# A change to a kernel

A Trainium2 kernel in raw Bass. Each change is traced through the code before it is run; then its result is given, and at the end why.

## The inputs

From the reference program:

~~~python
kernel_name = 'mk_flamingo_gated_d2_seqx_r8_1b5a06'
~~~

The reference program's inputs, by name, type and shape:

~~~text
x: float32 [8, 128, 512]
ctx_4096: float32 [8, 128, 512]
itok_BxS2_0_2047: int32 [8, 128]
g_xattn: float32 [2]
g_ffn: float32 [2]
L0_ffn_gate: float32 [8, 16]
L0_ffn_kernel: float32 [512, 512]
L0_ffn_bias: float32 [512]
L0_ffn_lora_A: float32 [16, 32, 512]
L0_ffn_lora_B: float32 [16, 512, 32]
L0_ffn_lora_A_shared: float32 [32, 512]
L0_ffn_lora_B_shared: float32 [512, 32]
L1_xattn_Wq: float32 [512, 512]
L1_xattn_Wk: float32 [512, 128]
L1_xattn_Wv: float32 [512, 128]
L1_xattn_Wo: float32 [512, 512]
L1_ffn_W_base: float32 [512, 512]
L1_ffn_b_base: float32 [512]
L1_ffn_W_gate: float32 [8, 512]
L1_ffn_W_thr: float32 [1, 512]
L1_ffn_b_thr: float32 [1]
L1_ffn_A: float32 [8, 16, 512]
L1_ffn_B: float32 [8, 512, 16]
~~~

## The kernel

This version passes the check below. Parts that the changes do not touch are left out, as marked.

~~~python
from contextlib import ExitStack
import concourse.bass as bass
import numpy as np
from concourse import mybir
ALU = mybir.AluOpType
ACT = mybir.ActivationFunctionType
AX = mybir.AxisListType
F32 = mybir.dt.float32
F32R = mybir.dt.float32r
I32 = mybir.dt.int32
P = 128
B = 8
D = 512
KC = D // P
SLOTS = 4
GROUPS = B // SLOTS
NL, R0 = 16, 32
H, G, DH = 32, 8, 16
REP = H // G
E, R1 = 8, 16
ER = E * R1
HGW = ER + E + 2
EPS = 1e-5
ROPE_THETA = 10000.0
BANKS = 8
class PsumRing:
    def __init__(self, setup, loop):
        self.place, self.before, self.count = {}, {}, [0] * BANKS
        self.end_of_setup = self.assign(setup, False)
        before = list(self.count)
        self.end_of_loop = self.assign(loop, True)
        self.per = [a - b for a, b in zip(self.count, before)]
# ... lines 33 to 48 left out
    def bank(self, name):
        return self.place[name][0]
    def nth(self, name, it):
        b, n, in_loop = self.place[name]
        return it * self.per[b] + n if in_loop else n
def setup_uses():
    u = [("GREP",)] + [("AEFF", c) for c in range(KC)] + [("LBT", c) for c in range(KC)]
    u += [("BEFF", h) for h in range(GROUPS)]
    u += [("AST",), ("BST",)] + [("AGT", c) for c in range(KC)] + [("MBT",)] + [("WBT", c) for c in range(KC)]
    return u
def loop_uses():
    u = [("CT", s) for s in range(SLOTS)]
    for s in range(SLOTS + 1):
        if s < SLOTS:
            u.append(("XT0", s))
        if s:
            u.append(("SIM", s - 1))
    u += [("CTX0", 0), ("CTX0", 1), ("KV", 0), ("CTX0", 2), ("CTX0", 3), ("KV", 1), ("XT1", 0), ("XT1", 1), ("KV", 2),
          ("AX", 0), ("FFN0", 0), ("XT1", 2), ("FFN0", 1), ("XT1", 3), ("KV", 3), ("AX", 1), ("FFN0", 2), ("XT2", 0),
          ("FFN0", 3), ("XT2", 1), ("Q", 0)]
    for s in range(SLOTS + 1):
        if s >= 2:
            u += [("UT", s - 2, 0), ("UT", s - 2, 1)]
        if s < SLOTS:
            u += [("KT", s)] + ([("Q", 1)] if s == 0 else []) + [("QN", s)]
        if s >= 2:
            u.append(("CNT", s - 2))
        if s == SLOTS:
            u.append(("XT3", 0))
        if s:
            u.append(("MT", s - 1))
        if s < SLOTS:
            u += [("QT", s, gp) for gp in range(G // 2)]
        if s >= 2:
            u.append(("WO", s - 2))
        if 0 < s < SLOTS - 1:
            u.append(("Q", s + 1))
        if s == SLOTS:
            u += [("HG", 0), ("BASE", 0), ("XT3", 1)]
        for g in range(G):
            if s:
                u.append(("S2", s - 1, g))
            if s < SLOTS:
                u.append(("S1", s, g))
            if s and g == 5:
                u.append(("PV", s - 1, 0))
        if s + 2 < SLOTS:
            u.append(("XT2", s + 2))
        if s:
            u.append(("PV", s - 1, 1))
    u += [("HG", 1), ("BASE", 1), ("UT", 3, 0), ("UT", 3, 1), ("XT3", 2), ("CNT", 3), ("HG", 2), ("BASE", 2),
          ("WO", 3), ("HWT", 0), ("HWT", 1), ("FREE", 0), ("FREE", 1), ("XT3", 3), ("HG", 3), ("BASE", 3), ("HWT", 2),
          ("HWT", 3), ("FREE", 2), ("FREE", 3)]
    return u
HT_ORDER = ([("XT1", 0), ("XT1", 1), ("XT1", 2), ("XT1", 3), ("XT2", 0), ("XT2", 1), ("XT2", 2), ("XT2", 3)]
            + [("CNT", 0), ("CNT", 1), ("CNT", 2), ("XT3", 0), ("XT3", 1), ("XT3", 2), ("CNT", 3), ("XT3", 3)])
HT_SIDE = {("XT1", 0): 0, ("XT1", 1): 1, ("XT1", 2): 0, ("XT1", 3): 1, ("XT2", 0): 0, ("XT2", 1): 1, ("XT2", 2): 1,
# ... lines 106 to 108 left out
GATE_STEPS = 11
def build(nc, x, ctx, pos, g_xattn, g_ffn, gate, w0, bias0, lora_a, lora_b, lora_as, lora_bs,
          wq, wk, wv, wo, w_base, b_base, w_gate, w_thr, b_thr, moe_a, moe_b, out):
    ring = PsumRing(setup_uses(), loop_uses())
    with ExitStack() as stack:
        def sb(name, shape, dt=F32):
            return stack.enter_context(nc.sbuf_tensor(name, [P] + shape, dt))
        def sem(name):
            return stack.enter_context(nc.semaphore(name))
# ... lines 118 to 120 left out
        mask_g = sb("mask_g", [2])
# ... lines 122 to 149 left out
        X = sb("X", [SLOTS, D])
        XB = sb("XB", [SLOTS, D])
        C = sb("C", [SLOTS, D])
        V1 = sb("V1", [SLOTS, G, 32])
        KO = sb("KO", [SLOTS, G * DH])
        XN = sb("XN", [2, D])
        HT = sb("HT", [2, KC, 2, P], F32R)
        KT1 = sb("KT1", [2, 2, G * DH])
        KS = sb("KS", [G // 2, 2, 2, 32])
        QN = sb("QN", [2, REP * P], F32R)
        sel_q = sb("sel_q", [G // 2, 6, 32], F32R)
        PR = sb("PR", [SLOTS, P])
        QT = sb("QT", [2, G // 2, REP * P], F32R)
        KBD = sb("KBD", [2, G // 2, 2, P], F32R)
        NM = sb("NM", [REP, G])
        NMHL = sb("NMHL", [REP, 2 * G])
        MT = sb("MT", [REP * P], F32R)
        PT = sb("PT", [G, REP * P])
        CU = sb("CU", [2, REP * P])
        RS = sb("RS", [2, REP, REP])
        AXT = sb("AXT", [2, 2, P], F32R)
        HWT = sb("HWT", [2, 2, P], F32R)
# ... lines 172 to 182 left out
        QO = XB[:, 1]
# ... lines 184 to 194 left out
        psum = [stack.enter_context(nc.psum_tensor(f"bank{n}", [P, 512], F32)) for n in range(BANKS)]
# ... lines 196 to 213 left out
        ct_ready, xt0_ready, max0_ready, exp0_done, sum0_inv, p0_ready = (
            sem(n) for n in ("ct_ready", "xt0_ready", "max0_ready", "exp0_done", "sum0_inv", "p0_ready"))
# ... lines 216 to 227 left out
        def filled_at(name, it=0):
            return filled[ring.bank(name)], ring.nth(name, it) + 1
        def drained(name, it=0):
# ... lines 231 to 266 left out
        def pair_n(p, it):
            return it * (SLOTS // 2) + (p + 1)
        def ln_n(layer, s, it):
            return it * 4 * SLOTS + (layer * SLOTS + s + 1)
        def ht_n(name, it):
            return it * len(HT_ORDER) + (HT_ORDER.index(name) + 1)
        def xb3_n(s, it):
            return it * SLOTS + (XB3_ORDER.index(s) + 1)
        def slot_n(s, it):
            return it * SLOTS + (s + 1)
# ... lines 277 to 309 left out
            def store_group(it):
                for s in range(SLOTS):
                    sp.wait_ge(resid_done, ln_n(3, s, it))
                    sp.dma_start(out[it * SLOTS + s], XB[:, s]).then_inc(out_stored[s], 16)
# ... lines 314 to 359 left out
            def ln_scale(layer, s, it):
                pool.wait_ge(ln_var, ln_n(layer, s, it))
                pool.tensor_tensor(ve[:, s % 2], mv[:, s % 2, 1:2], eps_t[:], ALU.add).then_inc(ln_eps, 1)
                pool.wait_ge(ln_eps, ln_n(layer, s, it))
                pool.tensor_tensor(rstd[:, s % 2], ve[:, s % 2], half_neg[:], ALU.pow).then_inc(ln_rstd, 1)
# ... lines 365 to 372 left out
            def rotate(dst, a, b, done):
                pool.tensor_tensor(dst[0], a[0], b[1], ALU.add).then_inc(done, 1)
                pool.tensor_tensor(dst[1], a[1], b[0], ALU.add).then_inc(done, 1)
            def k_add(s, it):
                pool.wait_ge(k_prod, 2 * slot_n(s, it))
                a, b = (KT1[:, s % 2, j].rearrange("p (g h d) -> p h g d", g=G, h=2) for j in range(2))
                o = KO[:, s].rearrange("p (g h d) -> p h g d", g=G, h=2)
                rotate([o[:, 0], o[:, 1]], [a[:, 0], a[:, 1]], [b[:, 0], b[:, 1]], ko_ready)
            def k_lo(s, it):
                pool.wait_ge(ks_hi, slot_n(s, it))
                pool.tensor_tensor(KS[:, :, :, 1], KO[:, s].rearrange("p (g n) -> p g n", n=32).unsqueeze(2)
                                   .to_broadcast([P, G // 2, 2, 32]), KS[:, :, :, 0], ALU.subtract).then_inc(ks_lo, 1)
            def q_add(s, it):
                pool.wait_ge(q_prod, 2 * slot_n(s, it))
                if s:
                    pool.wait_ge(*filled_at(("QN", s - 1), it))
                a, b = (qr[:, j].rearrange("p (g r h d) -> p h g r d", g=G, r=REP, h=2) for j in range(2))
                o = QO.rearrange("p (r g h d) -> p h g r d", g=G, r=REP, h=2)
                rotate([o[:, 0], o[:, 1]], [a[:, 0], a[:, 1]], [b[:, 0], b[:, 1]], qo_ready)
# ... lines 392 to 427 left out
        def _(act):
# ... lines 429 to 439 left out
            def copy(out_ap, in_ap):
                return act.activation(out_ap, in_ap, ACT.Copy)
# ... lines 442 to 468 left out
            def hi_of_transposed(name, it):
                act.wait_ge(*filled_at(name, it))
                copy(HT[:, 0, :, HT_SIDE[name]], psum[ring.bank(name)][:].rearrange("p (c t) -> p c t", c=KC)
                     ).then_inc(ht_hi, 1)
            def exp0(s, it):
                act.wait_ge(max0_ready, slot_n(s, it))
                act.activation(PR[:, s], psum[ring.bank(("SIM", s))][:, 0:P], ACT.Exp, bias=smx[:, s, 0:1],
                               accum_out=smx[:, s, 1:2]).then_inc(exp0_done, 1)
            def xt0_copy(s, it):
                act.wait_ge(*filled_at(("XT0", s), it))
                act.activation(xt0[:, s % 2], psum[ring.bank(("XT0", s))][:].rearrange("p (c t) -> p c t", c=KC),
                               ACT.Copy, scale=P ** -0.5).then_inc(xt0_ready, 1)
            def a_cat_hi(p, it):
                if p:
                    act.wait_ge(*filled_at(("AX", p - 1), it))
                copy(a_cat[:, 0, :, 0::2], a_eff[:, :, bass.ds(it * SLOTS + 2 * p, 2)]).then_inc(acat_hi, 1)
            def b_cat_hi(p, it):
                act.wait_ge(braw_ready, 2 * pair_n(p, it))
                copy(b_cat[:, 0], b_raw[:]).then_inc(bcat_hi, 1)
            def keys_hi(s, it):
                act.wait_ge(ko_ready, 2 * slot_n(s, it))
                if s:
                    act.wait_ge(*filled_at(("KT", s - 1), it))
                copy(KS[:, :, :, 0].bitcast(F32R), KO[:, s].rearrange("p (g n) -> p g n", n=32).unsqueeze(2)
                     .to_broadcast([P, G // 2, 2, 32])).then_inc(ks_hi, 1)
            def value_heads(s, it):
                act.wait_ge(k_prod, 2 * slot_n(s, it))
                copy(V1[:, s, :, 0:DH], psum[ring.bank(("KV", s))][:, P:2 * P].rearrange("p (g d) -> p g d", g=G)
                     ).then_inc(v_ready, 1)
            def axt_hi_part(p, it):
                act.wait_ge(*filled_at(("AX", p), it))
                copy(AXT[:, 0], psum[ring.bank(("AX", p))][:, 0:2 * P].rearrange("p (s t) -> p s t", s=2)
                     ).then_inc(axt_hi, 1)
            def experts_to_sbuf(s, it):
                act.wait_ge(*filled_at(("HG", s), it))
                copy(hgs[s // 2][:, s % 2], psum[ring.bank(("HG", s))][:, 0:HGW]).then_inc(hg_ready, 1)
            def gate_exponentials(p, it):
                act.wait_ge(gate_args, 2 * pair_n(p, it))
                act.activation(gt[:, 2 * p:2 * p + 2], gt[:, 2 * p:2 * p + 2], ACT.Exp).then_inc(gate_exp, 1)
            def hi_of_experts(s, it):
                act.wait_ge(*filled_at(("HWT", s), it))
                copy(HWT[:, s % 2, 0], psum[ring.bank(("HWT", s))][:, 0:P]).then_inc(hwt_hi, 1)
            with act.Fori(0, GROUPS, 1) as it:
                a_cat_hi(0, it)
                for s in range(SLOTS):
                    act.wait_ge(*filled_at(("CT", s), it))
                    copy(ct[:, s], psum[ring.bank(("CT", s))][:].rearrange("p (c t) -> p c t", c=KC)).then_inc(
                        ct_ready, 1)
                xt0_copy(0, it)
                for s in range(1, SLOTS):
                    xt0_copy(s, it)
                    exp0(s - 1, it)
                exp0(SLOTS - 1, it)
                b_cat_hi(0, it)
                value_heads(0, it)
                value_heads(1, it)
                keys_hi(0, it)
                hi_of_transposed(("XT1", 0), it)
                hi_of_transposed(("XT1", 1), it)
                value_heads(2, it)
                axt_hi_part(0, it)
                a_cat_hi(1, it)
                hi_of_transposed(("XT1", 2), it)
                hi_of_transposed(("XT1", 3), it)
                b_cat_hi(1, it)
                value_heads(3, it)
                axt_hi_part(1, it)
                hi_of_transposed(("XT2", 0), it)
                hi_of_transposed(("XT2", 1), it)
                for s in range(SLOTS + 1):
                    if s < SLOTS:
                        act.wait_ge(*filled_at(("KT", s), it))
                        for g2 in range(2):
                            act.activation(KBD[:, s % 2, :, g2], psum[ring.bank(("KT", s))][:].rearrange(
                                "p (g t) -> p g t", g=G // 2), ACT.Copy, scale=mask_g[:, g2:g2 + 1]).then_inc(
                                kbd_ready, 1)
                        act.wait_ge(*filled_at(("QN", s), it))
                        copy(QN[:, 0], psum[ring.bank(("QN", s))][:]).then_inc(qn_hi, 1)
                    if s >= 2:
                        hi_of_transposed(("CNT", s - 2), it)
                    if s == SLOTS:
                        hi_of_transposed(("XT3", 0), it)
                    if s:
                        act.wait_ge(*filled_at(("MT", s - 1), it))
                        copy(MT[0:2 * G], psum[ring.bank(("MT", s - 1))][0:2 * G]).then_inc(mt_ready, 1)
                    if s < SLOTS:
                        for gp in range(2):
                            act.wait_ge(*filled_at(("QT", s, gp), it))
                            copy(QT[:, s % 2, gp], psum[ring.bank(("QT", s, gp))][:]).then_inc(qt_by_act, 1)
                    if s + 1 < SLOTS:
                        keys_hi(s + 1, it)
# ... lines 560 to 566 left out
                                exp1_done, 1)
                    if s + 2 < SLOTS:
                        hi_of_transposed(("XT2", s + 2), it)
                    if s:
                        act.wait_ge(*filled_at(("PV", s - 1, 0), it))
                        copy(CU[:, 0], psum[ring.bank(("PV", s - 1, 0))][:]).then_inc(cu_by_act, 1)
                experts_to_sbuf(1, it)
                hi_of_transposed(("XT3", 2), it)
                hi_of_transposed(("CNT", 3), it)
                gate_exponentials(0, it)
# ... lines 577 to 585 left out
        def _(dve):
            def recip(out_ap, in_ap):
                return dve.reciprocal(out_ap, in_ap)
# ... lines 589 to 593 left out
            def rope(ins):
                step[0] += 1
                ins.then_inc(rope_step, 1)
                dve.wait_ge(rope_step, step[0])
# ... lines 598 to 626 left out
            def minus_hi(lo_ap, whole, hi_ap):
                return dve.tensor_tensor(lo_ap, whole, hi_ap.bitcast(F32), ALU.subtract)
# ... lines 629 to 662 left out
            def ln_moments(layer, s, it):
                if layer == 0:
                    dve.wait_ge(x_in[s], 16 * (it + 1))
                else:
                    dve.wait_ge(resid_done, ln_n(layer - 1, s, it))
                dve.bn_stats(stats[:, s % 2], X[:, s]).then_inc(ln_stats, 1)
                dve.wait_ge(ln_stats, ln_n(layer, s, it))
                dve.memset(wait_spot[:], 0.0)
                dve.bn_aggr(mv[:, s % 2], stats[:, s % 2]).then_inc(ln_var, 1)
            def ln_normalize(layer, s, it):
                dve.wait_ge(ln_rstd, ln_n(layer, s, it))
                if s >= 2:
                    dve.wait_ge(*filled_at((f"XT{layer}", s - 2), it))
                elif layer:
                    dve.wait_ge(*filled_at((f"XT{layer - 1}", s + 2), it))
                dve.tensor_scalar(XN[:, s % 2], X[:, s], mv[:, s % 2, 0:1], rstd[:, s % 2], ALU.subtract,
                                  ALU.mult).then_inc(xn_ready, 1)
            def lo_of_transposed(name, it):
                dve.wait_ge(ht_hi, ht_n(name, it))
                side = HT_SIDE[name]
                minus_hi(HT[:, 1, :, side], psum[ring.bank(name)][:].rearrange("p (c t) -> p c t", c=KC),
                         HT[:, 0, :, side]).then_inc(ht_lo, 1)
            def residual(layer, s, it):
                name = (("CTX0", "FFN0", "WO", "BASE")[layer], s)
                dve.wait_ge(*filled_at(name, it))
                y = psum[ring.bank(name)][:]
                if layer == 0:
                    dve.tensor_tensor(X[:, s], y, X[:, s], ALU.add).then_inc(resid_done, 1)
                elif layer == 2:
                    dve.scalar_tensor_tensor(out=X[:, s], in0=y, scalar=tg[:, 1:2], in1=X[:, s], op0=ALU.mult,
                                             op1=ALU.add).then_inc(resid_done, 1)
                elif layer == 1:
                    dve.wait_ge(xb_ready, slot_n(s, it))
                    dve.scalar_tensor_tensor(out=X[:, s], in0=y, scalar=tg[:, 2:3], in1=XB[:, s], op0=ALU.mult,
                                             op1=ALU.add).then_inc(resid_done, 1)
                else:
                    dve.wait_ge(xb3_ready, xb3_n(s, it))
                    dve.scalar_tensor_tensor(out=XB[:, s], in0=y, scalar=tg[:, 3:4], in1=XB[:, s], op0=ALU.mult,
                                             op1=ALU.add).then_inc(resid_done, 1)
            def max0(s, it):
                dve.wait_ge(*filled_at(("SIM", s), it))
                dve.tensor_reduce(smx[:, s, 0:1], psum[ring.bank(("SIM", s))][:, 0:P], AX.X, ALU.max,
                                  negate=True).then_inc(max0_ready, 1)
            def probabilities0(s, it):
                dve.wait_ge(exp0_done, slot_n(s, it))
                recip(smx[:, s, 2:3], smx[:, s, 1:2]).then_inc(sum0_inv, 1)
                dve.wait_ge(sum0_inv, slot_n(s, it))
                dve.tensor_scalar(PR[:, s], PR[:, s], smx[:, s, 2:3], tg[:, 0:1], ALU.mult, ALU.mult).then_inc(
                    p0_ready, 1)
            def a_cat_lo(p, it):
                dve.wait_ge(acat_hi, pair_n(p, it))
                minus_hi(a_cat[:, 1, :, 0::2], a_eff[:, :, bass.ds(it * SLOTS + 2 * p, 2)],
                         a_cat[:, 0, :, 0::2]).then_inc(acat_lo, 1)
            def b_raw_rows(p, it):
                if p:
                    dve.wait_ge(*filled_at(("FFN0", 2 * p - 1), it))
                for j in range(2):
                    r = R0 * (2 * p + j)
                    dve.tensor_copy(b_raw[64 * j:64 * j + R0], b_eff[r:r + R0, bass.ds(it, 1)].squeeze(1)
                                    ).then_inc(braw_ready, 1)
            def b_cat_lo(p, it):
                dve.wait_ge(bcat_hi, pair_n(p, it))
                minus_hi(b_cat[:, 1], b_raw[:], b_cat[:, 0]).then_inc(bcat_lo, 1)
            def axt_lo_part(p, it):
                dve.wait_ge(axt_hi, pair_n(p, it))
                minus_hi(AXT[:, 1], psum[ring.bank(("AX", p))][:, 0:2 * P].rearrange("p (s t) -> p s t", s=2),
                         AXT[:, 0]).then_inc(axt_lo, 1)
            def rotate_products(src, cos_out, sin_out, heads, s, it, done):
                c = rope_cos[:, bass.ds(it * SLOTS + s, 1)].to_broadcast([P, 2 * heads, DH // 2])
                t = rope_sin[:, bass.ds(it * SLOTS + s, 1)].rearrange("p b h d -> p b (h d)").to_broadcast(
                    [P, heads, DH])
                dve.tensor_tensor(cos_out.rearrange("p (h d) -> p h d", d=DH // 2),
                                  src.rearrange("p (h d) -> p h d", d=DH // 2), c, ALU.mult).then_inc(done, 1)
                dve.tensor_tensor(sin_out.rearrange("p (h d) -> p h d", d=DH),
                                  src.rearrange("p (h d) -> p h d", d=DH), t, ALU.mult).then_inc(done, 1)
            def k_products(s, it):
                dve.wait_ge(*filled_at(("KV", s), it))
                if s >= 2:
                    dve.wait_ge(ko_ready, 2 * slot_n(s - 2, it))
                rotate_products(psum[ring.bank(("KV", s))][:, 0:G * DH], KT1[:, s % 2, 0], KT1[:, s % 2, 1], G, s,
                                it, k_prod)
            def q_products(s, it):
                dve.wait_ge(*filled_at(("Q", s), it))
                rotate_products(psum[ring.bank(("Q", s))][:], qr[:, 0], qr[:, 1], H, s, it, q_prod)
            def negative_max(s, it):
                dve.wait_ge(max1_done, it * G * SLOTS + G * (s + 1))
                dve.tensor_copy(NMHL[:, :, 0:G].bitcast(F32R), NM[:]).then_inc(nm_hi, 1)
                dve.wait_ge(nm_hi, slot_n(s, it))
                dve.tensor_tensor(NMHL[:, :, G:2 * G], NM[:], NMHL[:, :, 0:G], ALU.subtract).then_inc(nm_lo, 1)
            def attention_rows(s, half, it):
                name = ("UT", s, half)
                n = it * 2 * SLOTS + (2 * s + half + 1)
                dve.wait_ge(*filled_at(name, it))
                u = psum[ring.bank(name)][:].rearrange("p (r j w) -> p r j w", r=REP, j=REP)
                recip(RS[:, half], u[:, :, :, DH]).then_inc(rs_ready, 1)
                dve.wait_ge(rs_ready, n)
                o = cn[:, half * (D // 2):(half + 1) * (D // 2)].rearrange("p (j r d) -> p r j d", j=REP, r=REP)
                dve.tensor_tensor(o, u[:, :, :, 0:DH], RS[:, half].unsqueeze(3).to_broadcast([P, REP, REP, DH]),
                                  ALU.mult).then_inc(cn_ready, 1)
            with dve.Fori(0, GROUPS, 1) as it:
# ... lines 763 to 767 left out
                ln_moments(0, 2, it)
                ln_normalize(0, 1, it)
                ln_moments(0, 3, it)
                max0(0, it)
                ln_normalize(0, 2, it)
                max0(1, it)
                probabilities0(0, it)
                ln_normalize(0, 3, it)
                max0(2, it)
                probabilities0(1, it)
                max0(3, it)
                probabilities0(2, it)
                probabilities0(3, it)
                b_cat_lo(0, it)
                for s in range(2):
                    residual(0, s, it)
                    ln_moments(1, s, it)
                ln_normalize(1, 0, it)
                k_products(0, it)
                ln_normalize(1, 1, it)
                for s in (2, 3):
                    residual(0, s, it)
                    ln_moments(1, s, it)
                k_products(1, it)
                lo_of_transposed(("XT1", 0), it)
                ln_normalize(1, 2, it)
                lo_of_transposed(("XT1", 1), it)
                ln_normalize(1, 3, it)
                k_products(2, it)
                axt_lo_part(0, it)
                a_cat_lo(1, it)
                residual(1, 0, it)
                ln_moments(2, 0, it)
# ... lines 801 to 816 left out
                ln_normalize(2, 2, it)
                q_products(0, it)
                ln_normalize(2, 3, it)
                for s in range(SLOTS + 1):
                    if s >= 2:
                        attention_rows(s - 2, 0, it)
                        attention_rows(s - 2, 1, it)
                    if s < SLOTS:
                        dve.wait_ge(qn_hi, slot_n(s, it))
                        minus_hi(QN[:, 1], psum[ring.bank(("QN", s))][:], QN[:, 0]).then_inc(qn_lo, 1)
                    if s >= 2:
                        lo_of_transposed(("CNT", s - 2), it)
                    if s == SLOTS:
                        lo_of_transposed(("XT3", 0), it)
                    if s < SLOTS:
                        for gp in range(2, 4):
                            dve.wait_ge(*filled_at(("QT", s, gp), it))
                            dve.tensor_copy(QT[:, s % 2, gp], psum[ring.bank(("QT", s, gp))][:]).then_inc(
                                qt_by_dve, 1)
                    if s + 1 < SLOTS and s < 2:
                        q_products(s + 1, it)
                    if s >= 2:
                        residual(2, s - 2, it)
                        ln_moments(3, s - 2, it)
                    if s + 1 < SLOTS and s >= 2:
                        q_products(s + 1, it)
                    if s == SLOTS:
                        lo_of_transposed(("XT3", 1), it)
                    if s < SLOTS:
                        for g in range(G):
                            gp, m = g // 2, g % 2
                            dve.wait_ge(*filled_at(("S1", s, g), it))
                            dve.tensor_reduce(NM[:, 2 * m:2 * m + 2, 2 * gp:2 * gp + 2],
                                              psum[ring.bank(("S1", s, g))][:].rearrange(
                                                  "p (r g t) -> p r g t", r=2, g=2), AX.X, ALU.max,
# ... lines 852 to 854 left out
                        ln_normalize(3, s - 2, it)
                    if s + 2 < SLOTS:
                        lo_of_transposed(("XT2", s + 2), it)
                    if s:
                        dve.wait_ge(*filled_at(("PV", s - 1, 1), it))
                        dve.tensor_copy(CU[:, 1], psum[ring.bank(("PV", s - 1, 1))][:]).then_inc(cu_by_dve, 1)
                count = [0]
                def gate_op(ins):
                    count[0] += 1
                    ins.then_inc(gate_step, 1)
                    dve.wait_ge(gate_step, it * (SLOTS // 2 * GATE_STEPS) + count[0])
# ... lines 866 to 896 left out
                def lo_of_experts(s):
                    dve.wait_ge(hwt_hi, slot_n(s, it))
                    minus_hi(HWT[:, s % 2, 1], psum[ring.bank(("HWT", s))][:, 0:P], HWT[:, s % 2, 0]).then_inc(
                        hwt_lo, 1)
# ... lines 901 to 919 left out
        def _(pe):
            def wait_each(waits, it):
                first, now = waits(0), waits(it)
                for n, (signal, value) in enumerate(first):
                    others = [(v, m) for m, (sg, v) in enumerate(first) if sg is signal and m != n]
                    if all((value, n) > other for other in others):
                        pe.wait_ge(*now[n])
            def take(name, it=0, data=lambda it: []):
                before = ring.before[name]
                wait_each(lambda it: ([drained(before, it)] if before is not None else []) + data(it), it)
                return psum[ring.bank(name)]
# ... lines 931 to 988 left out
            def contexts(s, it):
                pe.wait_ge(ctx_in[s], 16 * (it + 1))
                transposes(("CT", s), [C[:, s, c * P:(c + 1) * P] for c in range(KC)], it)
            def normalized(layer, s, it):
                pe.wait_ge(xn_ready, ln_n(layer, s, it))
                transposes((f"XT{layer}", s), [XN[:, s % 2, c * P:(c + 1) * P] for c in range(KC)], it)
            def scores0(s, it):
                bank = take(("SIM", s), it, lambda it: [(ct_ready, slot_n(s, it)), (xt0_ready, slot_n(s, it))])
                for c in range(KC):
                    mm = pe.matmul(bank[:, 0:P], xt0[:, s % 2, c], ct[:, s, c], start=(c == 0), stop=(c == KC - 1))
                mm.then_inc(filled[ring.bank(("SIM", s))], 1)
            def context0(s, it):
                pe.wait_ge(p0_ready, slot_n(s, it))
                pe.matmul(take(("CTX0", s), it)[:], PR[:, s], C[:, s], start=True, stop=True).then_inc(
                    filled[ring.bank(("CTX0", s))], 1)
            def keys_values(s, it):
                bank = take(("KV", s), it)
                for c in range(KC):
                    mm = pe.matmul(bank[:, 0:2 * P], ct[:, s, c], wkv[:, c], start=(c == 0), stop=(c == KC - 1))
                mm.then_inc(filled[ring.bank(("KV", s))], 1)
            def lora_down(p, it):
                pe.wait_ge(acat_lo, pair_n(p, it))
                pe.wait_ge(ht_lo, ht_n(("XT1", 2 * p + 1), it))
                bank = take(("AX", p), it)
                split_products(bank[:, 0:2 * P], lambda i, c: a_cat[:, i, c].rearrange("p b r -> p (b r)"),
                               lambda j, c: HT[:, j, c].rearrange("p s t -> p (s t)"), KC).then_inc(
                    filled[ring.bank(("AX", p))], 1)
            def ffn0(s, it):
                bank, half = take(("FFN0", s), it), slice(64 * (s % 2), 64 * (s % 2) + 64)
                split_products(bank[:], lambda i, c: HT[:, i, c, s % 2], lambda j, c: w0_s[:, j, c], KC, last=False)
                pe.wait_ge(axt_lo, pair_n(s // 2, it))
                pe.wait_ge(bcat_lo, pair_n(s // 2, it))
                split_products(bank[:], lambda i, c: AXT[half, i, s % 2], lambda j, c: b_cat[half, j], 1,
                               first=False).then_inc(filled[ring.bank(("FFN0", s))], 1)
            def queries(s, it):
                side = HT_SIDE[("XT2", s)]
                bank = take(("Q", s), it, lambda it: [(ht_lo, ht_n(("XT2", s), it))])
                split_products(bank[:], lambda i, c: HT[:, i, c, side], lambda j, c: wq_s[:, j, c], KC).then_inc(
                    filled[ring.bank(("Q", s))], 1)
            def keys_on_rows(s, it):
                pe.wait_ge(ks_lo, slot_n(s, it))
                transposes(("KT", s), [KS[:, gp].rearrange("p a b n -> p (a b n)") for gp in range(G // 2)], it)
            def queries_to_rows(s, it):
                pe.wait_ge(qo_ready, 2 * slot_n(s, it))
                transposes(("QN", s), [QO[:, r * P:(r + 1) * P] for r in range(REP)], it)
            def queries_on_rows(s, gp, it):
                bank = take(("QT", s, gp), it, lambda it: [(qn_lo, slot_n(s, it))])
                sel = sel_q[:, gp].rearrange("p b n -> p (b n)")
                pe.matmul(bank[:], sel[:, 0:P], QN[:, 0], start=True, stop=False)
                pe.matmul(bank[:], sel[:, 64:64 + P], QN[:, 1], start=False, stop=True).then_inc(
                    filled[ring.bank(("QT", s, gp))], 1)
# ... lines 1040 to 1048 left out
            def max_on_rows(s, it):
                pe.wait_ge(nm_lo, slot_n(s, it))
                bank = take(("MT", s), it)
                for r in range(REP):
                    mm = pe.transpose(bank[0:2 * G, r * P:(r + 1) * P], NMHL[:, r], ident[:])
                mm.then_inc(filled[ring.bank(("MT", s))], 1)
            def scores_less_max(s, g, it):
                bank = take(("S2", s, g), it, lambda it: [(mt_ready, slot_n(s, it))])
                pe.matmul(bank[:], KBD[:, s % 2, g // 2, g % 2], QT[:, s % 2, g // 2], start=True, stop=False)
                pe.matmul(bank[:], pick_g[:, g:g + 1].to_broadcast([P, P]), MT[:], start=False, stop=True).then_inc(
                    filled[ring.bank(("S2", s, g))], 1)
            def values(s, half, it):
                bank = take(("PV", s, half), it, lambda it: [
                    (v_ready, slot_n(s, it)), (exp1_done, it * G * SLOTS + (G * s + 4 * (half + 1)))])
                for j in range(4):
                    g = 4 * half + j
                    mm = pe.matmul(bank[32 * j:32 * j + 32], V1[:, s, g], PT[:, g], start=True, stop=True)
                mm.then_inc(filled[ring.bank(("PV", s, half))], 1)
            def values_to_tokens(s, half, it):
                transposes(("UT", s, half), [CU[:, half, r * P:(r + 1) * P] for r in range(REP)], it,
                           lambda it: [(cu_by_dve if half else cu_by_act, slot_n(s, it))])
            def outputs_on_rows(s, it):
                pe.wait_ge(cn_ready, 2 * slot_n(s, it))
                transposes(("CNT", s), [cn[:, c * P:(c + 1) * P] for c in range(KC)], it)
            def attention_out(s, it):
                bank = take(("WO", s), it, lambda it: [(ht_lo, ht_n(("CNT", s), it))])
                side = HT_SIDE[("CNT", s)]
                split_products(bank[:], lambda i, c: HT[:, i, c, side], lambda j, c: wo_s[:, j, c], KC).then_inc(
                    filled[ring.bank(("WO", s))], 1)
            def experts_down(s, it):
                side = HT_SIDE[("XT3", s)]
                bank = take(("HG", s), it, lambda it: [(ht_lo, ht_n(("XT3", s), it))])
                split_products(bank[:, 0:HGW], lambda i, c: HT[:, i, c, side], lambda j, c: ag_s[:, j, c],
                               KC).then_inc(filled[ring.bank(("HG", s))], 1)
            def base(s, it):
                side = HT_SIDE[("XT3", s)]
                split_products(take(("BASE", s), it)[:], lambda i, c: HT[:, i, c, side], lambda j, c: wb_s[:, j, c],
                               KC, last=False)
            def experts_on_rows(s, it):
                pe.wait_ge(hw_ready, slot_n(s, it))
                transposes(("HWT", s), [hgs[s // 2][:, s % 2, 0:ER]], it)
            def experts_up(s, it):
                pe.wait_ge(hwt_lo, slot_n(s, it))
                split_products(psum[ring.bank(("BASE", s))][:], lambda i, c: HWT[:, s % 2, i], lambda j, c: mb_s[:, j],
                               1, first=False).then_inc(filled[ring.bank(("BASE", s))], 1)
            with pe.Fori(0, GROUPS, 1) as it:
                for s in range(SLOTS):
                    contexts(s, it)
                for s in range(SLOTS + 1):
                    if s < SLOTS:
                        normalized(0, s, it)
                    if s:
                        scores0(s - 1, it)
                context0(0, it)
                context0(1, it)
                keys_values(0, it)
                context0(2, it)
                context0(3, it)
                keys_values(1, it)
                normalized(1, 0, it)
                normalized(1, 1, it)
                keys_values(2, it)
# ... lines 1111 to 1119 left out
                ffn0(3, it)
                normalized(2, 1, it)
                queries(0, it)
                for s in range(SLOTS + 1):
                    if s >= 2:
                        values_to_tokens(s - 2, 0, it)
                        values_to_tokens(s - 2, 1, it)
                    if s < SLOTS:
                        keys_on_rows(s, it)
                        if s == 0:
                            queries(1, it)
                        queries_to_rows(s, it)
                    if s >= 2:
                        outputs_on_rows(s - 2, it)
                    if s == SLOTS:
                        normalized(3, 0, it)
                    if s:
                        max_on_rows(s - 1, it)
                    if s < SLOTS:
                        for gp in range(G // 2):
                            queries_on_rows(s, gp, it)
                    if s >= 2:
                        attention_out(s - 2, it)
                    if 0 < s < SLOTS - 1:
                        queries(s + 1, it)
                    if s == SLOTS:
                        experts_down(0, it)
                        base(0, it)
# ... lines 1148 to 1154 left out
                            values(s - 1, 0, it)
                    if s + 2 < SLOTS:
                        normalized(2, s + 2, it)
                    if s:
                        values(s - 1, 1, it)
                experts_down(1, it)
                base(1, it)
                values_to_tokens(3, 0, it)
                values_to_tokens(3, 1, it)
                normalized(3, 2, it)
                outputs_on_rows(3, it)
                experts_down(2, it)
                base(2, it)
                attention_out(3, it)
                experts_on_rows(0, it)
                experts_on_rows(1, it)
                experts_up(0, it)
                experts_up(1, it)
                normalized(3, 3, it)
                experts_down(3, it)
                base(3, it)
                experts_on_rows(2, it)
# ... lines 1177 to 1180 left out
_INS = ["x", "ctx_4096", "itok_BxS2_0_2047", "g_xattn", "g_ffn", "L0_ffn_gate", "L0_ffn_kernel", "L0_ffn_bias",
# ... lines 1182 to 1184 left out
def kernel(**inputs):
# ... lines 1186 to 1189 left out
    for name in _INS:
        a = np.ascontiguousarray(inputs[name])
        arrays[f"in_{name}"] = a
        args.append(nc.dram_tensor(f"in_{name}", a.shape, mybir.dt.from_np(a.dtype), kind="ExternalInput").ap())
    args.append(nc.dram_tensor("out_0", (B, P, D), F32, kind="ExternalOutput").ap())
# ... lines 1195 to 1198 left out
~~~

## The check

Each version is built for the chip and then run in the instruction-level simulator with its race detector on. The run must end, and the outputs must be finite and agree with the reference within bounds. A version can fail by a data race, a semaphore race, a deadlock, NaN or inf, wrong values, a read of memory that it has not written, or a refusal by the build. The simulator fills memory that was never written with NaN and refuses most reads of bytes that still belong to an earlier tile. The race detector takes semaphore waits and drains, with what follows from them, as order. Queue order serves between TensorE's matmuls and transposes, except in the row-tile case below; on another engine it does not order a compute instruction's write after an earlier compute instruction's read, whatever the distance. It also counts as data races, when nothing orders them, two engines on one PSUM bank and 32-partition quadrant, reads included; two matmuls from different row tiles of one tiling mode into one bank and quadrant; and two Pool instructions in which different Q7 cores both read or both write the same 16 partitions, the cores being counted from each operand's start partition. A wait on an engine's compute instruction covers its earlier compute instructions. Most reads of SBUF or PSUM bytes last written under another tensor's name are refused, padding included.

## Change 1, to the kernel above

~~~diff
--- before.py
+++ after.py
@@ -58,31 +58,25 @@
     return u
 def loop_uses():
     u = [("CT", s) for s in range(SLOTS)]
-    for s in range(SLOTS + 1):
-        if s < SLOTS:
-            u.append(("XT0", s))
-        if s:
-            u.append(("SIM", s - 1))
-    u += [("CTX0", 0), ("CTX0", 1), ("KV", 0), ("CTX0", 2), ("CTX0", 3), ("KV", 1), ("XT1", 0), ("XT1", 1), ("KV", 2),
+    u += [("XT0", 0), ("XT0", 1), ("KV", 0), ("SIM", 0), ("XT0", 2), ("SIM", 1), ("XT0", 3), ("SIM", 2), ("SIM", 3),
+          ("CTX0", 0), ("CTX0", 1), ("KV", 1), ("CTX0", 2), ("CTX0", 3), ("XT1", 0), ("XT1", 1), ("KV", 2),
           ("AX", 0), ("FFN0", 0), ("XT1", 2), ("FFN0", 1), ("XT1", 3), ("KV", 3), ("AX", 1), ("FFN0", 2), ("XT2", 0),
-          ("FFN0", 3), ("XT2", 1), ("Q", 0)]
+          ("FFN0", 3), ("XT2", 1), ("Q", 0), ("KT", 0), ("Q", 1), ("QN", 0)]
     for s in range(SLOTS + 1):
         if s >= 2:
             u += [("UT", s - 2, 0), ("UT", s - 2, 1)]
-        if s < SLOTS:
-            u += [("KT", s)] + ([("Q", 1)] if s == 0 else []) + [("QN", s)]
+        if s:
+            u.append(("MT", s - 1))
         if s >= 2:
             u.append(("CNT", s - 2))
         if s == SLOTS:
             u.append(("XT3", 0))
-        if s:
-            u.append(("MT", s - 1))
+        if 0 < s < SLOTS - 1:
+            u.append(("Q", s + 1))
         if s < SLOTS:
             u += [("QT", s, gp) for gp in range(G // 2)]
         if s >= 2:
             u.append(("WO", s - 2))
-        if 0 < s < SLOTS - 1:
-            u.append(("Q", s + 1))
         if s == SLOTS:
             u += [("HG", 0), ("BASE", 0), ("XT3", 1)]
         for g in range(G):
@@ -94,11 +88,13 @@
                 u.append(("PV", s - 1, 0))
         if s + 2 < SLOTS:
             u.append(("XT2", s + 2))
+        if s + 1 < SLOTS:
+            u += [("KT", s + 1), ("QN", s + 1)]
         if s:
             u.append(("PV", s - 1, 1))
-    u += [("HG", 1), ("BASE", 1), ("UT", 3, 0), ("UT", 3, 1), ("XT3", 2), ("CNT", 3), ("HG", 2), ("BASE", 2),
-          ("WO", 3), ("HWT", 0), ("HWT", 1), ("FREE", 0), ("FREE", 1), ("XT3", 3), ("HG", 3), ("BASE", 3), ("HWT", 2),
-          ("HWT", 3), ("FREE", 2), ("FREE", 3)]
+    u += [("HG", 1), ("BASE", 1), ("UT", 3, 0), ("UT", 3, 1), ("XT3", 2), ("CNT", 3), ("HG", 2), ("WO", 3),
+          ("BASE", 2), ("HWT", 0), ("HWT", 1), ("FREE", 0), ("XT3", 3), ("FREE", 1), ("HG", 3), ("BASE", 3),
+          ("HWT", 2), ("HWT", 3), ("FREE", 2), ("FREE", 3)]
     return u
 HT_ORDER = ([("XT1", 0), ("XT1", 1), ("XT1", 2), ("XT1", 3), ("XT2", 0), ("XT2", 1), ("XT2", 2), ("XT2", 3)]
             + [("CNT", 0), ("CNT", 1), ("CNT", 2), ("XT3", 0), ("XT3", 1), ("XT3", 2), ("CNT", 3), ("XT3", 3)])
@@ -499,6 +495,14 @@
                 act.wait_ge(*filled_at(("AX", p), it))
                 copy(AXT[:, 0], psum[ring.bank(("AX", p))][:, 0:2 * P].rearrange("p (s t) -> p s t", s=2)
                      ).then_inc(axt_hi, 1)
+            def key_blocks(s, it):
+                act.wait_ge(*filled_at(("KT", s), it))
+                for g2 in range(2):
+                    act.activation(KBD[:, s % 2, :, g2], psum[ring.bank(("KT", s))][:].rearrange(
+                        "p (g t) -> p g t", g=G // 2), ACT.Copy, scale=mask_g[:, g2:g2 + 1]).then_inc(kbd_ready, 1)
+            def queries_hi(s, it):
+                act.wait_ge(*filled_at(("QN", s), it))
+                copy(QN[:, 0], psum[ring.bank(("QN", s))][:]).then_inc(qn_hi, 1)
             def experts_to_sbuf(s, it):
                 act.wait_ge(*filled_at(("HG", s), it))
                 copy(hgs[s // 2][:, s % 2], psum[ring.bank(("HG", s))][:, 0:HGW]).then_inc(hg_ready, 1)
@@ -515,42 +519,39 @@
                     copy(ct[:, s], psum[ring.bank(("CT", s))][:].rearrange("p (c t) -> p c t", c=KC)).then_inc(
                         ct_ready, 1)
                 xt0_copy(0, it)
-                for s in range(1, SLOTS):
-                    xt0_copy(s, it)
-                    exp0(s - 1, it)
-                exp0(SLOTS - 1, it)
+                xt0_copy(1, it)
+                exp0(0, it)
+                xt0_copy(2, it)
+                exp0(1, it)
+                xt0_copy(3, it)
+                exp0(2, it)
+                exp0(3, it)
+                value_heads(0, it)
                 b_cat_hi(0, it)
-                value_heads(0, it)
-                value_heads(1, it)
                 keys_hi(0, it)
                 hi_of_transposed(("XT1", 0), it)
                 hi_of_transposed(("XT1", 1), it)
+                value_heads(1, it)
+                axt_hi_part(0, it)
                 value_heads(2, it)
-                axt_hi_part(0, it)
                 a_cat_hi(1, it)
                 hi_of_transposed(("XT1", 2), it)
                 hi_of_transposed(("XT1", 3), it)
                 b_cat_hi(1, it)
+                axt_hi_part(1, it)
                 value_heads(3, it)
-                axt_hi_part(1, it)
                 hi_of_transposed(("XT2", 0), it)
                 hi_of_transposed(("XT2", 1), it)
+                key_blocks(0, it)
+                queries_hi(0, it)
                 for s in range(SLOTS + 1):
-                    if s < SLOTS:
-                        act.wait_ge(*filled_at(("KT", s), it))
-                        for g2 in range(2):
-                            act.activation(KBD[:, s % 2, :, g2], psum[ring.bank(("KT", s))][:].rearrange(
-                                "p (g t) -> p g t", g=G // 2), ACT.Copy, scale=mask_g[:, g2:g2 + 1]).then_inc(
-                                kbd_ready, 1)
-                        act.wait_ge(*filled_at(("QN", s), it))
-                        copy(QN[:, 0], psum[ring.bank(("QN", s))][:]).then_inc(qn_hi, 1)
+                    if s:
+                        act.wait_ge(*filled_at(("MT", s - 1), it))
+                        copy(MT[0:2 * G], psum[ring.bank(("MT", s - 1))][0:2 * G]).then_inc(mt_ready, 1)
                     if s >= 2:
                         hi_of_transposed(("CNT", s - 2), it)
                     if s == SLOTS:
                         hi_of_transposed(("XT3", 0), it)
-                    if s:
-                        act.wait_ge(*filled_at(("MT", s - 1), it))
-                        copy(MT[0:2 * G], psum[ring.bank(("MT", s - 1))][0:2 * G]).then_inc(mt_ready, 1)
                     if s < SLOTS:
                         for gp in range(2):
                             act.wait_ge(*filled_at(("QT", s, gp), it))
@@ -567,9 +568,13 @@
                                 exp1_done, 1)
                     if s + 2 < SLOTS:
                         hi_of_transposed(("XT2", s + 2), it)
+                    if s + 1 < SLOTS:
+                        queries_hi(s + 1, it)
                     if s:
                         act.wait_ge(*filled_at(("PV", s - 1, 0), it))
                         copy(CU[:, 0], psum[ring.bank(("PV", s - 1, 0))][:]).then_inc(cu_by_act, 1)
+                    if s + 1 < SLOTS:
+                        key_blocks(s + 1, it)
                 experts_to_sbuf(1, it)
                 hi_of_transposed(("XT3", 2), it)
                 hi_of_transposed(("CNT", 3), it)
@@ -744,6 +749,9 @@
             def q_products(s, it):
                 dve.wait_ge(*filled_at(("Q", s), it))
                 rotate_products(psum[ring.bank(("Q", s))][:], qr[:, 0], qr[:, 1], H, s, it, q_prod)
+            def queries_lo(s, it):
+                dve.wait_ge(qn_hi, slot_n(s, it))
+                minus_hi(QN[:, 1], psum[ring.bank(("QN", s))][:], QN[:, 0]).then_inc(qn_lo, 1)
             def negative_max(s, it):
                 dve.wait_ge(max1_done, it * G * SLOTS + G * (s + 1))
                 dve.tensor_copy(NMHL[:, :, 0:G].bitcast(F32R), NM[:]).then_inc(nm_hi, 1)
@@ -768,33 +776,34 @@
                 ln_moments(0, 2, it)
                 ln_normalize(0, 1, it)
                 ln_moments(0, 3, it)
+                ln_normalize(0, 2, it)
                 max0(0, it)
-                ln_normalize(0, 2, it)
+                ln_normalize(0, 3, it)
                 max0(1, it)
                 probabilities0(0, it)
-                ln_normalize(0, 3, it)
                 max0(2, it)
                 probabilities0(1, it)
                 max0(3, it)
                 probabilities0(2, it)
                 probabilities0(3, it)
-                b_cat_lo(0, it)
+                k_products(0, it)
                 for s in range(2):
                     residual(0, s, it)
                     ln_moments(1, s, it)
+                b_cat_lo(0, it)
                 ln_normalize(1, 0, it)
-                k_products(0, it)
+                residual(0, 2, it)
                 ln_normalize(1, 1, it)
-                for s in (2, 3):
-                    residual(0, s, it)
-                    ln_moments(1, s, it)
+                residual(0, 3, it)
+                ln_moments(1, 2, it)
+                lo_of_transposed(("XT1", 0), it)
+                lo_of_transposed(("XT1", 1), it)
+                ln_moments(1, 3, it)
                 k_products(1, it)
-                lo_of_transposed(("XT1", 0), it)
                 ln_normalize(1, 2, it)
-                lo_of_transposed(("XT1", 1), it)
+                axt_lo_part(0, it)
                 ln_normalize(1, 3, it)
                 k_products(2, it)
-                axt_lo_part(0, it)
                 a_cat_lo(1, it)
                 residual(1, 0, it)
                 ln_moments(2, 0, it)
@@ -817,14 +826,11 @@
                 ln_normalize(2, 2, it)
                 q_products(0, it)
                 ln_normalize(2, 3, it)
+                queries_lo(0, it)
                 for s in range(SLOTS + 1):
                     if s >= 2:
                         attention_rows(s - 2, 0, it)
                         attention_rows(s - 2, 1, it)
-                    if s < SLOTS:
-                        dve.wait_ge(qn_hi, slot_n(s, it))
-                        minus_hi(QN[:, 1], psum[ring.bank(("QN", s))][:], QN[:, 0]).then_inc(qn_lo, 1)
-                    if s >= 2:
                         lo_of_transposed(("CNT", s - 2), it)
                     if s == SLOTS:
                         lo_of_transposed(("XT3", 0), it)
@@ -855,6 +861,8 @@
                         ln_normalize(3, s - 2, it)
                     if s + 2 < SLOTS:
                         lo_of_transposed(("XT2", s + 2), it)
+                    if s + 1 < SLOTS:
+                        queries_lo(s + 1, it)
                     if s:
                         dve.wait_ge(*filled_at(("PV", s - 1, 1), it))
                         dve.tensor_copy(CU[:, 1], psum[ring.bank(("PV", s - 1, 1))][:]).then_inc(cu_by_dve, 1)
@@ -1094,17 +1102,20 @@
             with pe.Fori(0, GROUPS, 1) as it:
                 for s in range(SLOTS):
                     contexts(s, it)
-                for s in range(SLOTS + 1):
-                    if s < SLOTS:
-                        normalized(0, s, it)
-                    if s:
-                        scores0(s - 1, it)
+                normalized(0, 0, it)
+                normalized(0, 1, it)
+                keys_values(0, it)
+                scores0(0, it)
+                normalized(0, 2, it)
+                scores0(1, it)
+                normalized(0, 3, it)
+                scores0(2, it)
+                scores0(3, it)
                 context0(0, it)
                 context0(1, it)
-                keys_values(0, it)
+                keys_values(1, it)
                 context0(2, it)
                 context0(3, it)
-                keys_values(1, it)
                 normalized(1, 0, it)
                 normalized(1, 1, it)
                 keys_values(2, it)
@@ -1120,28 +1131,26 @@
                 ffn0(3, it)
                 normalized(2, 1, it)
                 queries(0, it)
+                keys_on_rows(0, it)
+                queries(1, it)
+                queries_to_rows(0, it)
                 for s in range(SLOTS + 1):
                     if s >= 2:
                         values_to_tokens(s - 2, 0, it)
                         values_to_tokens(s - 2, 1, it)
-                    if s < SLOTS:
-                        keys_on_rows(s, it)
-                        if s == 0:
-                            queries(1, it)
-                        queries_to_rows(s, it)
+                    if s:
+                        max_on_rows(s - 1, it)
                     if s >= 2:
                         outputs_on_rows(s - 2, it)
                     if s == SLOTS:
                         normalized(3, 0, it)
-                    if s:
-                        max_on_rows(s - 1, it)
+                    if 0 < s < SLOTS - 1:
+                        queries(s + 1, it)
                     if s < SLOTS:
                         for gp in range(G // 2):
                             queries_on_rows(s, gp, it)
                     if s >= 2:
                         attention_out(s - 2, it)
-                    if 0 < s < SLOTS - 1:
-                        queries(s + 1, it)
                     if s == SLOTS:
                         experts_down(0, it)
                         base(0, it)
@@ -1155,6 +1164,9 @@
                             values(s - 1, 0, it)
                     if s + 2 < SLOTS:
                         normalized(2, s + 2, it)
+                    if s + 1 < SLOTS:
+                        keys_on_rows(s + 1, it)
+                        queries_to_rows(s + 1, it)
                     if s:
                         values(s - 1, 1, it)
                 experts_down(1, it)
@@ -1164,13 +1176,13 @@
                 normalized(3, 2, it)
                 outputs_on_rows(3, it)
                 experts_down(2, it)
+                attention_out(3, it)
                 base(2, it)
-                attention_out(3, it)
                 experts_on_rows(0, it)
                 experts_on_rows(1, it)
                 experts_up(0, it)
+                normalized(3, 3, it)
                 experts_up(1, it)
-                normalized(3, 3, it)
                 experts_down(3, it)
                 base(3, it)
                 experts_on_rows(2, it)
~~~

### Trace

1. Hunks in order.
 - `loop_uses`, first part: KV 0 moves before SIM 0; KV 1 moves between CTX0 1 and CTX0 2; KT 0, Q 1, QN 0 leave the second loop; MT precedes CNT; Q(s+1) precedes QT. PSUM banks follow this list.
 - `loop_uses`, second part: KT and QN of s+1 follow XT2; in the tail WO 3 precedes BASE 2 and XT3 3 goes between FREE 0 and FREE 1.
 - ACT helpers `key_blocks` and `queries_hi`: KBD, QN[:, 0], `kbd_ready`, `qn_hi`.
 - ACT loop: `value_heads`, `axt_hi_part` reordered; MT copy moved up; `queries_hi(s + 1)` and `key_blocks(s + 1)` moved to the end of step s.
 - DVE: `queries_lo` helper; `ln_normalize`, `max0`, `k_products`, `residual`, `b_cat_lo`, `lo_of_transposed`, `axt_lo_part` reordered.
 - PE: head unrolled, `keys_values(0)` before `scores0(0)`; `keys_on_rows` and `queries_to_rows` moved to the end of the preceding step; tail reordered.

2. Does the list still match PE issue order? Head: CT 0-3, XT0 0, XT0 1, KV 0, SIM 0, XT0 2, SIM 1, XT0 3, SIM 2, SIM 3, CTX0 0, CTX0 1, KV 1, CTX0 2, CTX0 3. The PE calls run identically. A middle trip, s=2: UT 0 twice, MT 1, CNT 0, Q 3, QT 2, WO 0, the g loop, KT 3, QN 3, PV; PE agrees. Tail: HG 2, WO 3, BASE 2, HWT 0, HWT 1, FREE 0, XT3 3, FREE 1 against `attention_out(3)`, `base(2)`, `experts_on_rows(0)`, `experts_on_rows(1)`, `experts_up(0)`, `normalized(3, 3)`, `experts_up(1)`. The two orders agree.

3. `keys_values(0, it)` in its new place. It reads `ct[:, s, c]` as the stationary operand, and its only explicit wait comes from `bank = take(("KV", s), it)`, with the default empty `data`. The bytes are written by ACT: `copy(ct[:, s], psum[...CT...]).then_inc(ct_ready, 1)`. The wait that covered this read stood in `scores0`: `(ct_ready, slot_n(s, it))`. Formerly all four `scores0` calls, up to `ct_ready >= 4` at it=0, preceded `keys_values(0)`. Now the first PE wait on `ct_ready` written in these lines is `scores0(0)`, which follows `keys_values(0)`.

4. Is there another route from ACT's ct[:, 0] copy to that matmul? The PE waits before it are these.
 - `contexts(0..3)`: `ctx_in[s]`, DMA completions of C.
 - `normalized(0, 0)` and `normalized(0, 1)`: `xn_ready` at 1 and 2 for it=0. DVE increments it in `ln_normalize`, after `ln_rstd` from Pool, itself after `ln_var` from DVE, after `x_in`. None of these is an ACT increment following the copy.
 - DVE may already have run `a_cat_lo(0)` in its unprinted opening lines. That waits on `acat_hi`, but ACT issues `a_cat_hi(0, it)` before the ct copies, so it covers none of them.
 - `max0(0)` and anything needing `exp0` depend on SIM 0, which is after KV 0.
 So no data semaphore carries the order.

5. Could the bank wait carry it? `take` waits on `drained(before, it)`, the former occupant of the bank. KV 0 is the seventh use of the iteration: CT 0, 1, 2, 3, XT0 0, XT0 1, KV 0. There are `BANKS = 8`. If the ring goes round the banks, seven uses fall on seven different banks, and the former occupant of KV 0's bank belongs to setup or to the previous iteration. Its drain precedes the current CT copy or is independent of it. `assign` is left out, so a ring that reused a CT bank this early is not excluded; with nothing but these six uses taken, and a ring meant to let banks rest, that would be strange. In the former order KV 0 sat at position 15, where such reuse was natural, but `scores0` already covered the data.

6. Does queue order help? ct is written by ACT and read by PE. The overview page of the Trainium skill says the engines run in parallel and synchronize only through semaphores. Timing may favour ACT, since PE stands on the layer-norm chain, so the values could well be right. Only the order is absent, on it=0 and again on it=1, where `ct_ready` would have to reach 5. The finding is an unordered write and read of ct[:, 0]. `keys_values(1)` is safe: `scores0(1)` precedes it.

7. KBD at the new place. `key_blocks(s + 1)` writes KBD[:, (s+1) % 2], which `scores_less_max(s - 1, g)` reads during step s. For s=1 it is KBD[:, 0]. ACT waits for KT(s+1) filled, and PE issues `keys_on_rows(s + 1)` after the g loop of step s. Matmuls complete in program order, so the S2 reads are over. Closed by `act.wait_ge(*filled_at(("KT", s), it))`.

8. QN at the new place. `queries_hi(s + 1)` overwrites QN[:, 0], read by `queries_on_rows(s, gp)`; PE issues QN(s+1) after those in step s, and ACT waits for QN(s+1) filled. `queries_lo` waits on `qn_hi`, which also separates the ACT and DVE reads of that bank. The qr buffer: `q_products(2)` at s=1 follows `queries_lo(1)`, reached only after QN 1, and so after `qo_ready` for slot 1. No fault here.

9. MT and NMHL. The MT copy waits for MT(s-1) filled, which PE issues after S2(s-2) of the step before. `negative_max(s)` rewrites NMHL after `max1_done` of S1(s), which PE issues after MT(s-1). Both hold.

10. Cycles? `queries_to_rows(s + 1)` at the end of step s needs `q_products(s + 1)`, issued by DVE in the middle of step s on Q(s+1), filled earlier in the same step; for s=0 Q 1 precedes the loop. On DVE, `lo_of_transposed(("XT1", 0))` now precedes `ln_moments(1, 3)`, while ACT reaches that hi part after `keys_hi(0)`, which needs Pool's `k_add(0)`. If Pool put `k_add(0)` behind `ln_scale(1, 3)`, that would be a cycle. Pool's loop is left out; DVE formerly issued `k_products(0)` before `ln_moments(1, 2)`, which suggests an earlier place. Left open.

11. Weighing. The missing `ct_ready` wait is met first, in the head of the first iteration, and does not depend on the schedule. The possible Pool cycle comes later and rests on unprinted lines. What could spare the version is a bank wait that happens to cover ct[:, 0], which seven uses over eight banks make unlikely. The forecast is a data race on ct between ACT's copy and the `keys_values(0)` matmuls.

Verdict before the run: it fails with a data race (chance of passing: 7 in 100).

### Result

The version failed with a data race.

~~~text
RaceCondition: Single-core race (core 0)
READ(PT) without proper synchronization with prior op WRITE(PT) which is Activation instruction #33, but this READ is only synchronized with Activation instructions through #32.
Prior Instruction I-440 : ACT Activation wait:S[filled0]>=R[Activation_tmp_437] out=[dt.float32@PT_set:[[4096, 128], [1, 512]]] in=[dt.float32@bank0_set:[[512, 128], [1, 512]], 0, 1, 0] func=ActivationFunctionType.Copy  update:S[ct_ready]++1
Current Instruction I-1850 :  PE Matmult out=[dt.float32@bank6_set:[[512, 128], [1, 256]]] in=[dt.float32@wkv_set:[[1024, 128], [1, 256]], dt.float32@PT_set:[[4096, 128], [1, 128]]] start_tensor_calc=True stop_tensor_calc=False tile_size=(128, 128) tile_position=(0, 0) 
~~~

## Trying a fix

Step 3 found this. ACT #33, I-440, is the `ct_ready` copy from bank0, reported under PT, likely ct's storage; I-1850 is `keys_values(0)` reading it into bank6, ordered only through #32. `keys_values` can itself wait for `ct_ready` at its slot, whatever calls precede it.

~~~diff
--- before.py
+++ after.py
@@ -1011,5 +1011,5 @@
                     filled[ring.bank(("CTX0", s))], 1)
             def keys_values(s, it):
-                bank = take(("KV", s), it)
+                bank = take(("KV", s), it, lambda it: [(ct_ready, slot_n(s, it))])
                 for c in range(KC):
                     mm = pe.matmul(bank[:, 0:2 * P], ct[:, s, c], wkv[:, c], start=(c == 0), stop=(c == KC - 1))
~~~

`ct_ready` reaches `slot_n(s, it)` only after the copy of ct[:, s], in both iterations. ACT issues all four copies before `xt0_copy(0)`, needing nothing from KV 0, so the wait adds no cycle; `wait_each` keeps the larger count if the bank wait uses the same semaphore. No new count arises. The remaining risk is step 10's possible cycle through Pool's unprinted order, or another hidden race in left-out lines; a pass is more likely. Chance of passing: 76 in 100.

The patched version passed the check.

The run confirms that the wait in `keys_values` removes the race, and in simulation neither the cycle of step 10 nor a hidden race stopped the version; it was not run on a chip. This is a cure: the first KV matmul now waits for the copy that it reads. For s from 1 to 3 earlier waits already cover the read. The change keeps its whole order, and the only overlap given up is the faulty one. That `ct` lies in PT follows from the message: the printed copy that raises `ct_ready` writes `ct[:, s]`, and the message gives its output as PT.

## Why change 1 failed

An operand that another engine writes needs a wait between that write and the matmul, in the call itself or earlier in PE's order. This is the check's rule. Before the change, `scores0` on `ct_ready` and `xt0_ready` and `context0` on `p0_ready` supplied it, since ACT issues `xt0_copy` and `exp0` after the ct copies. The Trainium skill's overview says engines synchronize only through semaphores, so a chip could also read stale bytes (not run).

The trace in hindsight. The forecast was right, and step 3 decided it. Step 4 ruled out other routes; its remark that `acat_hi` precedes the ct copies fits the message, though the part about `a_cat_lo(0)` rests on left-out DVE lines. Step 5 guessed at `assign`; the two banks in the message differ, as seven uses on seven banks would have it. Step 3 names only one of the waits that covered the read before: `xt0_ready` in the same `scores0` calls and `p0_ready` in `context0` covered it too. Step 10's open doubt about a Pool cycle is settled in simulation: the patched version keeps that DVE order and ends.

To carry over. When an instruction is moved ahead of others in its engine's queue, list the semaphore waits that stood in the instructions it now precedes, and check that it carries its own wait for each operand that another engine or a DMA writes, or that an earlier wait still covers it.
